# A change to a kernel

A Trainium2 kernel in raw Bass. Each change is traced through the code before it is run; then its result is given, and at the end why.

## The inputs

From the reference program:

~~~python
kernel_name = 'mk_conv_seq_d2_conv_nchw1024_r2_0e93b4'
~~~

The reference program's inputs, by name, type and shape:

~~~text
x: float32 [16, 512, 32, 32]
L0_conv_w1: float32 [32, 64, 144]
L0_conv_b1: float32 [2048]
L0_conv_w2: float32 [32, 16, 64]
L0_conv_b2: float32 [512]
L1_conv_theta_w: float32 [128, 512]
L1_conv_theta_b: float32 [128]
L1_conv_phi_w: float32 [128, 512]
L1_conv_phi_b: float32 [128]
L1_conv_g_w: float32 [128, 512]
L1_conv_g_b: float32 [128]
L1_conv_w_w: float32 [512, 128]
L1_conv_w_b: float32 [512]
L1_conv_bn_gamma: float32 [512]
L1_conv_bn_beta: float32 [512]
L1_conv_bn_mean: float32 [512]
L1_conv_bn_var: float32 [512]
~~~

## The kernel

This version passes the check below.

~~~python
import concourse.bass as bass
from concourse import mybir
from contextlib import ExitStack
F32 = mybir.dt.float32
F32R = mybir.dt.float32r
ALU = mybir.AluOpType
ACT = mybir.ActivationFunctionType
AX = mybir.AxisListType
P = 128
BATCH, CHANNELS, SIDE = 16, 512, 32
PIXELS = SIDE * SIDE
PITCH = SIDE + 2
PADDED = PITCH * PITCH
BLOCKS = CHANNELS // P
HALF = PIXELS // 2
HALF_ROWS = SIDE // 2
HIDDEN, MODEL_CH, WINDOW = 64, 16, 144
MODELS = 32
GROUPS = BLOCKS
PAIRS = 4
SLOTS = 2 * GROUPS
GROUP_CHUNKS = 9
SHIFTS = [(0, 0)] + [(r, c) for r in (-1, 0, 1) for c in (-1, 0, 1) if (r, c) != (0, 0)]
QBLOCKS = PIXELS // P
QUARTER = 2 * P
QUARTERS = PIXELS // QUARTER
ROWS_HELD = 4
ARRIVAL = (1, 3, 0, 2)
BY_VECTOR = 2
BN_EPS = 1e-5
def conv_attention(nc, x, w1_rows, w2_t, proj_t, ww, per_channel, out):
    with ExitStack() as ctx:
        def sb(name, shape, dt=F32):
            return ctx.enter_context(nc.sbuf_tensor(name, shape, dt))
        def sem(name):
            return ctx.enter_context(nc.semaphore(name))
        xp = sb("xp", [P, BLOCKS, PADDED])
        xp_hi = sb("xp_hi", [P, BLOCKS, PADDED], F32R)
        xp_lo = sb("xp_lo", [P, BLOCKS, PADDED], F32R)
        x1 = sb("x1", [P, BLOCKS, PIXELS])
        x1_hi = sb("x1_hi", [P, BLOCKS, PIXELS], F32R)
        x1_lo = sb("x1_lo", [P, BLOCKS, PIXELS], F32R)
        hidden = sb("hidden", [P, PAIRS, HALF])
        w_first = sb("w_first", [P, GROUPS, PAIRS, HIDDEN])
        w_last = sb("w_last", [P, GROUPS, PAIRS, HIDDEN])
        w_mid_hi = sb("w_mid_hi", [P, GROUPS, PAIRS, P], F32R)
        w_mid_lo = sb("w_mid_lo", [P, GROUPS, PAIRS, P], F32R)
        w2s = sb("w2s", [P, GROUPS * PAIRS, 2 * MODEL_CH])
        wp_hi = sb("wp_hi", [P, 3, BLOCKS, P], F32R)
        wp_lo = sb("wp_lo", [P, 3, BLOCKS, P], F32R)
        ww_hi = sb("ww_hi", [P, CHANNELS], F32R)
        ww_lo = sb("ww_lo", [P, CHANNELS], F32R)
        tp_hi = sb("tp_hi", [P, 2, PIXELS], F32R)
        tp_lo = sb("tp_lo", [P, 2, PIXELS], F32R)
        g_hi = sb("g_hi", [P, QBLOCKS, P], F32R)
        g_lo = sb("g_lo", [P, QBLOCKS, P], F32R)
        probs = sb("probs", [P, 2, PIXELS])
        pt_hi = sb("pt_hi", [P, QBLOCKS, QUARTER], F32R)
        pt_lo = sb("pt_lo", [P, QBLOCKS, QUARTER], F32R)
        y_hi = sb("y_hi", [P, QUARTER], F32R)
        y_lo = sb("y_lo", [P, QUARTER], F32R)
        ident = sb("ident", [P, P])
        columns = sb("columns", [P, per_channel.shape[1]])
        b1s, b2s, pbs = columns[:, 0:16], columns[:, 16:20], columns[:, 20:23]
        bn = columns[:, 23:43].rearrange("p (v k) -> p v k", v=5)
        inv = sb("inv", [P, BLOCKS])
        shift = sb("shift", [P, BLOCKS])
        bn_a = sb("bn_a", [P, BLOCKS])
        bn_b = sb("bn_b", [P, BLOCKS])
        neg_max = sb("neg_max", [P, 2])
        row_sum = sb("row_sum", [P, ROWS_HELD])
        row_inv = sb("row_inv", [P, ROWS_HELD])
        hidden_halves = hidden[:, :, :].rearrange("p q n -> p (q n)").rearrange("p (s n) -> p s n", s=2)
        softmax_rows = [probs[:, 0, :], probs[:, 1, :], hidden_halves[:, 0, :], hidden_halves[:, 1, :]]
        g_t = hidden_halves[:, 1, :]
        def stage(n, a):
            whole = isinstance(n, int) and n == 0
            return softmax_rows[a if whole else min(a, 2)]
        mid_raw = x1[:, 0:2, :].rearrange("p k n -> p (k n)").rearrange("p (g q m) -> p g q m", g=GROUPS, q=PAIRS)
        wp_raw = x1[:, 2:4, :].rearrange("p k n -> p (k n)")[:, 0:3 * BLOCKS * P].rearrange(
            "p (w k o) -> p w k o", w=3, k=BLOCKS)
        ww_raw = x1[:, 3, PIXELS - BLOCKS * P:PIXELS].rearrange("p (k o) -> p k o", k=BLOCKS)
        ps = ctx.enter_context(nc.psum_tensor("ps", [P, 8, HALF], F32))
        BANK_T, BANK_Y, BANK_DX = 4, 6, 7
        def y_bank(j):
            return BANK_Y + j % 2
        def z_bank(j, v):
            return y_bank(j + 1 - v)
        score_banks = [ps[:, 0:2, :], ps[:, 2:4, :]]
        def padded(t, k):
            return t[:, k, :].rearrange("p (h w) -> p h w", w=PITCH)
        padded_all = xp[:, :, :].rearrange("p k (h w) -> p k h w", w=PITCH)
        def shifted(t, chunk, half):
            dr, dc = SHIFTS[chunk // BLOCKS]
            r0 = 1 + dr + HALF_ROWS * half
            return padded(t, chunk % BLOCKS)[:, r0:r0 + HALF_ROWS, 1 + dc:1 + dc + SIDE]
        def inside(t, k):
            return padded(t, k)[:, 1:1 + SIDE, 1:1 + SIDE]
        w_mid_loaded = sem("w_mid_loaded")
        w_l0_loaded = sem("w_l0_loaded")
        w_l1_loaded = sem("w_l1_loaded")
        borders_zero = sem("borders_zero")
        w_mid_zero = sem("w_mid_zero")
        weights_zero = sem("weights_zero")
        ident_zero = sem("ident_zero")
        ident_ready = sem("ident_ready")
        w_mid_rounded = sem("w_mid_rounded")
        w_mid_split = sem("w_mid_split")
        wp_rounded = sem("wp_rounded")
        wp_split = sem("wp_split")
        bn_step = sem("bn_step")
        var_ready = sem("var_ready")
        std_ready = sem("std_ready")
        ww_scaled = sem("ww_scaled")
        ww_transposed = sem("ww_transposed")
        ww_rounded = sem("ww_rounded")
        ww_split = sem("ww_split")
        x_loaded = [sem(f"x_loaded_{a}") for a in range(BLOCKS)]
        xp_copied = sem("xp_copied")
        xp_rounded = sem("xp_rounded")
        xp_split_odd = sem("xp_split_odd")
        xp_split_even = sem("xp_split_even")
        hidden_summed = sem("hidden_summed")
        hidden_ready = sem("hidden_ready")
        dx_summed = sem("dx_summed")
        x1_ready = sem("x1_ready")
        x1_rounded = sem("x1_rounded")
        x1_split = sem("x1_split")
        projected = sem("projected")
        proj_biased = sem("proj_biased")
        tp_split = sem("tp_split")
        scored = sem("scored")
        max_found = sem("max_found")
        exp_done = sem("exp_done")
        inv_done = sem("inv_done")
        normalized = sem("normalized")
        transposed = sem("transposed")
        t_rounded = sem("t_rounded")
        t_split = sem("t_split")
        y_summed = sem("y_summed")
        y_rounded = sem("y_rounded")
        y_split = sem("y_split")
        z_summed = sem("z_summed")
        out_added = sem("out_added")
        stored = [sem("stored_0"), sem("stored_1")]
        TH, PH, G = 0, 1, 2
        PROJECTIONS = [(0, TH, 4), (0, PH, 5), (1, PH, 4), (0, G, 5), (1, G, 4), (1, TH, 6)]
        TP_ORDER = [p[:2] for p in PROJECTIONS if p[1] != G]
        def proj_step(half, w):
            return [p[:2] for p in PROJECTIONS].index((half, w))
        T_PER = 2 * (QBLOCKS + 1)
        block = ctx.enter_context(nc.Block())
        @block.sync
        def _(sp):
            def load_x(n, a):
                k = ARRIVAL[a]
                sp.dma_start(stage(n, a), x[n, k * P:(k + 1) * P, :]).then_inc(x_loaded[a], 16)
            def load_first_blocks(n):
                sp.wait_ge(transposed, (n - 1) * T_PER)
                load_x(n, 0)
                load_x(n, 1)
            def store_quarter(n, j):
                sp.wait_ge(out_added, n * 8 + 2 * j + 2)
                sp.dma_start(out[n, :, j * QUARTER:(j + 1) * QUARTER].rearrange("(k p) n -> p k n", p=P),
                             x1[:, :, j * QUARTER:(j + 1) * QUARTER]).then_inc(stored[j // 2], 16)
            def batch(n, has_next, has_second):
                if has_next:
                    sp.wait_ge(dx_summed, n * SLOTS + SLOTS)
                    load_x(n + 1, 2)
                    sp.wait_ge(xp_copied, (n + 1) * BLOCKS + 3)
                    load_x(n + 1, 3)
                for j in range(QUARTERS):
                    store_quarter(n, j)
                if has_second:
                    load_first_blocks(n + 2)
            load_x(0, 0)
            load_x(0, 1)
            rows = w1_rows.rearrange("(g r) d -> r g d", g=GROUPS)
            sp.wait_ge(w_mid_zero, 1)
            for q in range(PAIRS):
                at, cut = 2 * P * q, 32 * q + 16
                sp.dma_start(mid_raw[0:cut, :, q, 0:HIDDEN], rows[at + P:at + P + cut]).then_inc(w_mid_loaded, 16)
                sp.dma_start(mid_raw[cut:P, :, q, HIDDEN:P], rows[at + P + cut:at + 2 * P]).then_inc(w_mid_loaded, 16)
            load_x(0, 2)
            load_x(0, 3)
            sp.wait_ge(weights_zero, 1)
            for q in range(PAIRS):
                at = 2 * P * q
                sp.dma_start(w_first[32 * q:P, :, q, :], rows[at + 32 * q:at + P]).then_inc(w_l0_loaded, 16)
                sp.dma_start(w_last[0:32 * q + 32, :, q, :],
                             rows[at + 2 * P:at + 2 * P + 32 * q + 32]).then_inc(w_l0_loaded, 16)
            for half in range(2):
                sp.dma_start(w2s[half * HIDDEN:(half + 1) * HIDDEN, :, half * MODEL_CH:(half + 1) * MODEL_CH],
                             w2_t[half].rearrange("m d c -> d m c")).then_inc(w_l0_loaded, 16)
            sp.dma_start(columns[:, :], per_channel).then_inc(w_l0_loaded, 16)
            for w in range(3):
                sp.dma_start(wp_raw[:, w, :, :], proj_t[w].rearrange("(k p) o -> p k o", p=P)).then_inc(w_l1_loaded, 16)
            sp.dma_start(ww_raw, ww.rearrange("(k p) o -> p k o", p=P)).then_inc(w_l1_loaded, 16)
            sp.wait_ge(xp_copied, 2)
            load_x(1, 0)
            load_x(1, 1)
            with sp.Fori(0, BATCH - 2) as n:
                batch(n, True, True)
            batch(BATCH - 2, True, False)
            batch(BATCH - 1, False, False)
            for s in stored:
                sp.wait_ge(s, 16 * 2 * BATCH)
        W_MID_DMAS, W_L0_DMAS, W_L1_DMAS = 2 * PAIRS, 2 * PAIRS + 3, 4
        @block.tensor
        def _(pe):
            mm = nc.tensor.matmul
            def hidden_mid(n, s, q):
                half, grp = divmod(s, GROUPS)
                chunk = GROUP_CHUNKS * grp + 2 * q + 1
                if s > 0:
                    pe.wait_ge(hidden_ready, (n * SLOTS + s - 1) * PAIRS + q + 1)
                elif q < 2:
                    pe.wait_ge(xp_split_odd, n * BY_VECTOR + q + 1)
                if s == 1 and q == 0:
                    pe.wait_ge(xp_split_even, (n + 1) * (BLOCKS - BY_VECTOR))
                mid_hi, mid_lo = w_mid_hi[:, grp, q, :], w_mid_lo[:, grp, q, :]
                for i, (w, image) in enumerate(((mid_hi, xp_hi), (mid_hi, xp_lo), (mid_lo, xp_hi))):
                    mm(ps[:, q, :], w, shifted(image, chunk, half), start=(i == 0), stop=False, skip_group_check=True)
            def hidden_ends(n, s, q):
                half, grp = divmod(s, GROUPS)
                chunk = GROUP_CHUNKS * grp + 2 * q
                if s == 0 and q == 0:
                    pe.wait_ge(xp_copied, (n + 1) * BLOCKS)
                mm(ps[0:HIDDEN, q, :], w_first[:, grp, q, :], shifted(xp, chunk, half), start=False, stop=True,
                   skip_group_check=True)
                mm(ps[HIDDEN:P, q, :], w_last[:, grp, q, :], shifted(xp, chunk + 2, half), start=False, stop=True,
                   skip_group_check=True).then_inc(hidden_summed, 1)
            def dx(n, s):
                pe.wait_ge(hidden_ready, n * SLOTS * PAIRS + (s + 1) * PAIRS)
                if s > 0:
                    pe.wait_ge(x1_ready, n * SLOTS + s)
                elif not (isinstance(n, int) and n == 0):
                    pe.wait_ge(out_added, n * 8)
                for q in range(PAIRS):
                    last = mm(ps[32 * q:32 * q + 32, BANK_DX, :], w2s[:, (s % GROUPS) * PAIRS + q, :],
                              hidden[:, q, :], start=True, stop=True)
                last.then_inc(dx_summed, 1)
            def project(n, half, w):
                step = proj_step(half, w)
                bank = ps[:, PROJECTIONS[step][2], :]
                if step in (0, 2):
                    pe.wait_ge(x1_split, n * SLOTS + GROUPS * (half + 1))
                if 2 <= step < 5:
                    pe.wait_ge(tp_split, n * 4 + step - 1)
                cols = slice(half * HALF, (half + 1) * HALF)
                for k in range(BLOCKS):
                    mm(bank, wp_hi[:, w, k, :], x1_hi[:, k, cols], start=(k == 0), stop=False)
                    mm(bank, wp_hi[:, w, k, :], x1_lo[:, k, cols], start=False, stop=False)
                    last = mm(bank, wp_lo[:, w, k, :], x1_hi[:, k, cols], start=False, stop=(k == BLOCKS - 1))
                last.then_inc(projected, 1)
            def scores(n, i):
                if i == 0:
                    pe.wait_ge(tp_split, n * 4 + 3)
                if i == QBLOCKS // 2:
                    pe.wait_ge(tp_split, n * 4 + 4)
                if i >= 2:
                    pe.wait_ge(exp_done, n * QBLOCKS + i - 1)
                rows = slice(i * P, (i + 1) * P)
                for half in range(2):
                    bank, cols = ps[:, 2 * (i % 2) + half, :], slice(half * HALF, (half + 1) * HALF)
                    mm(bank, tp_hi[:, TH, rows], tp_hi[:, PH, cols], start=True, stop=False)
                    mm(bank, tp_hi[:, TH, rows], tp_lo[:, PH, cols], start=False, stop=False)
                    last = mm(bank, tp_lo[:, TH, rows], tp_hi[:, PH, cols], start=False, stop=True)
                last.then_inc(scored, 1)
            def transpose(n, tau):
                for u in range(2):
                    if tau == 0:
                        src = g_t
                        if u == 0:
                            pe.wait_ge(proj_biased, n * 6 + 5)
                    else:
                        if u == 0:
                            pe.wait_ge(normalized, n * QBLOCKS + tau)
                        pe.wait_ge(t_split, n * T_PER + 2 * (tau - 1) + u + 1)
                        src = softmax_rows[(tau - 1) % ROWS_HELD]
                    for v in range(4):
                        c = (4 * u + v) * P
                        last = nc.tensor.transpose(ps[:, BANK_T + u, v * P:(v + 1) * P], src[:, c:c + P], ident[:, :])
                    last.then_inc(transposed, 1)
            def attend(n, j):
                if j > 0:
                    pe.wait_ge(out_added, n * 8 + 2 * j - 1)
                bank = ps[:, y_bank(j), 0:QUARTER]
                for m in range(QBLOCKS):
                    if m % 4 == 0:
                        pe.wait_ge(t_split, n * T_PER + 2 * (2 * j + 2) + m // 4 + 1)
                    mm(bank, g_hi[:, m, :], pt_hi[:, m, :], start=(m == 0), stop=False)
                    mm(bank, g_hi[:, m, :], pt_lo[:, m, :], start=False, stop=False)
                    last = mm(bank, g_lo[:, m, :], pt_hi[:, m, :], start=False, stop=(m == QBLOCKS - 1))
                last.then_inc(y_summed, 1)
            def output(n, j, v):
                if v == 0:
                    pe.wait_ge(y_rounded, n * QUARTERS + j + 1)
                    if j > 0:
                        pe.wait_ge(out_added, n * 8 + 2 * j)
                places = [ps[:, z_bank(j, v), e * QUARTER:(e + 1) * QUARTER] for e in range(2)]
                for e in range(2):
                    c = slice((2 * v + e) * P, (2 * v + e + 1) * P)
                    mm(places[e], ww_hi[:, c], y_hi[:, :], start=(e == 0), stop=False, skip_group_check=True)
                    mm(places[e], ww_lo[:, c], y_hi[:, :], start=False, stop=False, skip_group_check=True)
                if v == 0:
                    pe.wait_ge(y_split, n * QUARTERS + j + 1)
                for e in range(2):
                    c = slice((2 * v + e) * P, (2 * v + e + 1) * P)
                    last = mm(places[e], ww_hi[:, c], y_lo[:, :], start=False, stop=True, skip_group_check=True)
                last.then_inc(z_summed, 1)
            def image_slot(n, s):
                for q in range(PAIRS):
                    hidden_mid(n, s, q)
                hidden_ends(n, s, 0)
                dx(n, s - 1)
                for q in range(1, PAIRS):
                    hidden_ends(n, s, q)
            def batch(n, has_next):
                project(n, 0, TH)
                dx(n, SLOTS - 1)
                project(n, 0, PH)
                project(n, 1, PH)
                project(n, 0, G)
                scores(n, 0)
                project(n, 1, G)
                scores(n, 1)
                transpose(n, 0)
                for i in range(QBLOCKS):
                    j = i // 2
                    if i % 2 == 0:
                        if i + 2 < QBLOCKS:
                            scores(n, i + 2)
                        elif has_next:
                            hidden_mid(n + 1, 0, 0)
                            hidden_mid(n + 1, 0, 1)
                        if j > 0:
                            attend(n, j - 1)
                        transpose(n, i + 1)
                        if i == 0:
                            project(n, 1, TH)
                    else:
                        if j > 0:
                            output(n, j - 1, 0)
                        if i + 2 < QBLOCKS:
                            scores(n, i + 2)
                        elif has_next:
                            hidden_mid(n + 1, 0, 2)
                            hidden_mid(n + 1, 0, 3)
                        transpose(n, i + 1)
                        if j > 0:
                            output(n, j - 1, 1)
                if has_next:
                    hidden_ends(n + 1, 0, 0)
                    hidden_ends(n + 1, 0, 1)
                attend(n, QUARTERS - 1)
                if has_next:
                    hidden_ends(n + 1, 0, 2)
                    hidden_ends(n + 1, 0, 3)
                output(n, QUARTERS - 1, 0)
                output(n, QUARTERS - 1, 1)
                if has_next:
                    for s in range(1, SLOTS):
                        image_slot(n + 1, s)
            pe.wait_ge(w_mid_split, 1)
            for q in range(PAIRS):
                hidden_mid(0, 0, q)
            pe.wait_ge(w_l0_loaded, 16 * W_L0_DMAS)
            for q in range(PAIRS):
                hidden_ends(0, 0, q)
            for s in range(1, GROUPS):
                pe.wait_ge(w_mid_split, s + 1)
                image_slot(0, s)
            pe.wait_ge(ident_ready, 1)
            pe.wait_ge(ww_scaled, BLOCKS)
            for k in range(BLOCKS):
                last = nc.tensor.transpose(ps[:, BANK_Y, k * P:(k + 1) * P], ww_raw[:, k, :], ident[:, :])
            last.then_inc(ww_transposed, 1)
            for s in range(GROUPS, SLOTS):
                image_slot(0, s)
            pe.wait_ge(wp_split, 1)
            pe.wait_ge(ww_split, 1)
            with pe.Fori(0, BATCH - 1) as n:
                batch(n, True)
            batch(BATCH - 1, False)
        @block.scalar
        def _(act):
            activation = nc.scalar.activation
            def relu(n, s, q):
                act.wait_ge(hidden_summed, n * SLOTS * PAIRS + s * PAIRS + q + 1)
                if q == 0 and s > 0:
                    act.wait_ge(dx_summed, n * SLOTS + s)
                grp = s % GROUPS
                activation(hidden[:, q, :], ps[:, q, :], ACT.Relu,
                           bias=b1s[:, grp * PAIRS + q:grp * PAIRS + q + 1]).then_inc(hidden_ready, 1)
            def round_x1(n, s):
                half, grp = divmod(s, GROUPS)
                act.wait_ge(x1_ready, n * SLOTS + s + 1)
                cols = slice(half * HALF, (half + 1) * HALF)
                nc.scalar.copy(x1_hi[:, grp, cols], x1[:, grp, cols]).then_inc(x1_rounded, 1)
            def bias_projection(n, half, w):
                step = proj_step(half, w)
                act.wait_ge(projected, n * 6 + step + 1)
                cols = slice(half * HALF, (half + 1) * HALF)
                if w == G:
                    act.wait_ge(dx_summed, n * SLOTS + SLOTS)
                dst = g_t[:, cols] if w == G else tp_hi[:, w, cols]
                activation(dst, ps[:, PROJECTIONS[step][2], :], ACT.Identity,
                           bias=pbs[:, w:w + 1]).then_inc(proj_biased, 1)
            def exp_rows(n, i):
                act.wait_ge(max_found, n * QBLOCKS + i + 1)
                if i < 3:
                    act.wait_ge(xp_copied, last_x_copied(n, i))
                else:
                    act.wait_ge(transposed, n * T_PER + 2 * (i - ROWS_HELD) + 4)
                e = slice(i % ROWS_HELD, i % ROWS_HELD + 1)
                activation(softmax_rows[i % ROWS_HELD], score_banks[i % 2], ACT.Exp,
                           bias=neg_max[:, i % 2:i % 2 + 1], accum_out=row_sum[:, e]).then_inc(exp_done, 1)
            def last_x_copied(n, i):
                if isinstance(n, int) and n == BATCH - 1:
                    return BATCH * BLOCKS
                return (n + 1) * BLOCKS + (i + 1 if i < 2 else BLOCKS)
            def round_transposed(n, tau):
                for u in range(2):
                    act.wait_ge(transposed, n * T_PER + 2 * tau + u + 1)
                    src = ps[:, BANK_T + u, :].rearrange("p (m n) -> p m n", m=4)
                    if tau == 0:
                        dst = g_hi[:, 4 * u:4 * u + 4, :]
                    else:
                        if u == 0 and tau >= 3 and tau % 2 == 1:
                            act.wait_ge(y_summed, n * QUARTERS + (tau - 1) // 2)
                        c = (tau - 1) % 2 * P
                        dst = pt_hi[:, 4 * u:4 * u + 4, c:c + P]
                    nc.scalar.copy(dst, src).then_inc(t_rounded, 1)
            def round_y(n, j):
                act.wait_ge(y_summed, n * QUARTERS + j + 1)
                if j > 0:
                    act.wait_ge(z_summed, n * 8 + 2 * j)
                nc.scalar.copy(y_hi[:, :], ps[:, y_bank(j), 0:QUARTER]).then_inc(y_rounded, 1)
            def round_image(n, a):
                act.wait_ge(xp_copied, n * BLOCKS + a + 1)
                nc.scalar.copy(xp_hi[:, ARRIVAL[a], :], xp[:, ARRIVAL[a], :]).then_inc(xp_rounded, 1)
            def image_slot(n, s):
                relu(n, s, 0)
                round_x1(n, s - 1)
                for q in range(1, PAIRS):
                    relu(n, s, q)
            def batch(n, has_next):
                bias_projection(n, 0, TH)
                round_x1(n, SLOTS - 1)
                bias_projection(n, 0, PH)
                if has_next:
                    round_image(n + 1, 0)
                bias_projection(n, 1, PH)
                if has_next:
                    round_image(n + 1, 1)
                bias_projection(n, 0, G)
                if has_next:
                    round_image(n + 1, 2)
                bias_projection(n, 1, G)
                exp_rows(n, 0)
                round_transposed(n, 0)
                exp_rows(n, 1)
                exp_rows(n, 2)
                for i in range(QBLOCKS):
                    j = i // 2
                    if i % 2 == 0 and j > 0:
                        if i + 2 < QBLOCKS:
                            exp_rows(n, i + 2)
                        round_y(n, j - 1)
                        round_transposed(n, i + 1)
                    else:
                        round_transposed(n, i + 1)
                        if i == 0:
                            bias_projection(n, 1, TH)
                        if 2 < i + 2 < QBLOCKS:
                            exp_rows(n, i + 2)
                    if i == 6 and has_next:
                        round_image(n + 1, 3)
                if has_next:
                    relu(n + 1, 0, 0)
                    relu(n + 1, 0, 1)
                round_y(n, QUARTERS - 1)
                if has_next:
                    relu(n + 1, 0, 2)
                    relu(n + 1, 0, 3)
                    for s in range(1, SLOTS):
                        image_slot(n + 1, s)
            round_image(0, 0)
            act.wait_ge(w_mid_loaded, 16 * W_MID_DMAS)
            for grp in range(GROUPS):
                nc.scalar.copy(w_mid_hi[:, grp, :, :], mid_raw[:, grp, :, :]).then_inc(w_mid_rounded, 1)
                if grp < BLOCKS - 1:
                    round_image(0, grp + 1)
            act.wait_ge(w_l0_loaded, 16 * W_L0_DMAS)
            for q in range(PAIRS):
                relu(0, 0, q)
            act.wait_ge(w_l1_loaded, 16 * W_L1_DMAS)
            nc.scalar.copy(wp_hi[:, :, :, :], wp_raw).then_inc(wp_rounded, 1)
            act.wait_ge(var_ready, 1)
            nc.scalar.sqrt(bn_b[:, :], bn_a[:, :]).then_inc(std_ready, 1)
            nc.scalar.preload_act_table(ACT.Exp)
            for s in range(1, GROUPS):
                image_slot(0, s)
            act.wait_ge(ww_transposed, 1)
            nc.scalar.copy(ww_hi[:, :], ps[:, BANK_Y, :]).then_inc(ww_rounded, 1)
            for s in range(GROUPS, SLOTS):
                image_slot(0, s)
            with act.Fori(0, BATCH - 1) as n:
                batch(n, True)
            batch(BATCH - 1, False)
        @block.vector
        def _(dve):
            stt = nc.vector.scalar_tensor_tensor
            def sum_x1(n, s):
                half, grp = divmod(s, GROUPS)
                dve.wait_ge(dx_summed, n * SLOTS + s + 1)
                image = inside(xp, grp)[:, half * HALF_ROWS:(half + 1) * HALF_ROWS, :]
                stt(out=x1[:, grp, half * HALF:(half + 1) * HALF].rearrange("p (h w) -> p h w", w=SIDE),
                    in0=ps[:, BANK_DX, :].rearrange("p (h w) -> p h w", w=SIDE), scalar=b2s[:, grp:grp + 1],
                    in1=image, op0=ALU.add, op1=ALU.add).then_inc(x1_ready, 1)
            def split_x1(n, s):
                half, grp = divmod(s, GROUPS)
                cols = slice(half * HALF, (half + 1) * HALF)
                dve.wait_ge(x1_rounded, n * SLOTS + s + 1)
                nc.vector.tensor_tensor(x1_lo[:, grp, cols], x1[:, grp, cols], x1_hi[:, grp, cols].bitcast(F32),
                                        ALU.subtract).then_inc(x1_split, 1)
            def split_projection(n, half, w):
                step = proj_step(half, w)
                dve.wait_ge(proj_biased, n * 6 + step + 1)
                cols = slice(half * HALF, (half + 1) * HALF)
                stt(out=tp_lo[:, w, cols], in0=ps[:, PROJECTIONS[step][2], :], scalar=pbs[:, w:w + 1],
                    in1=tp_hi[:, w, cols].bitcast(F32), op0=ALU.add, op1=ALU.subtract).then_inc(tp_split, 1)
            def copy_image(n, a):
                dve.wait_ge(x_loaded[a], (n + 1) * 16)
                nc.vector.tensor_copy(inside(xp, ARRIVAL[a]), stage(n, a).rearrange("p (h w) -> p h w", w=SIDE)
                                      ).then_inc(xp_copied, 1)
            def split_image(n, a):
                k = ARRIVAL[a]
                dve.wait_ge(xp_rounded, n * BLOCKS + a + 1)
                nc.vector.tensor_tensor(xp_lo[:, k, :], xp[:, k, :], xp_hi[:, k, :].bitcast(F32),
                                        ALU.subtract).then_inc(xp_split_odd, 1)
            def find_max(n, i):
                dve.wait_ge(scored, n * QBLOCKS + i + 1)
                nc.vector.tensor_reduce(neg_max[:, i % 2:i % 2 + 1], score_banks[i % 2], op=ALU.max, axis=AX.XY,
                                        negate=True).then_inc(max_found, 1)
            def invert_sum(n, i):
                e = slice(i % ROWS_HELD, i % ROWS_HELD + 1)
                dve.wait_ge(exp_done, n * QBLOCKS + i + 1)
                nc.vector.reciprocal(row_inv[:, e], row_sum[:, e]).then_inc(inv_done, 1)
            def split_transposed(n, tau):
                for u in range(2):
                    dve.wait_ge(t_rounded, n * T_PER + 2 * tau + u + 1)
                    src = ps[:, BANK_T + u, :].rearrange("p (m n) -> p m n", m=4)
                    if tau == 0:
                        hi, lo = (t[:, 4 * u:4 * u + 4, :] for t in (g_hi, g_lo))
                    else:
                        c = (tau - 1) % 2 * P
                        hi, lo = (t[:, 4 * u:4 * u + 4, c:c + P] for t in (pt_hi, pt_lo))
                    nc.vector.tensor_tensor(lo, src, hi.bitcast(F32), ALU.subtract).then_inc(t_split, 1)
            def split_y(n, j):
                dve.wait_ge(y_rounded, n * QUARTERS + j + 1)
                nc.vector.tensor_tensor(y_lo[:, :], ps[:, y_bank(j), 0:QUARTER], y_hi[:, :].bitcast(F32),
                                        ALU.subtract).then_inc(y_split, 1)
            def add_out(n, j, v):
                dve.wait_ge(z_summed, n * 8 + 2 * j + v + 1)
                for e in range(2):
                    k = 2 * v + e
                    place = x1[:, k, j * QUARTER:(j + 1) * QUARTER]
                    last = stt(out=place, in0=ps[:, z_bank(j, v), e * QUARTER:(e + 1) * QUARTER],
                               scalar=shift[:, k:k + 1], in1=place, op0=ALU.add, op1=ALU.add)
                last.then_inc(out_added, 1)
            def batch(n, has_next):
                split_projection(n, 0, TH)
                sum_x1(n, SLOTS - 1)
                split_x1(n, SLOTS - 1)
                if has_next:
                    dve.wait_ge(hidden_summed, (n + 1) * SLOTS * PAIRS)
                    copy_image(n + 1, 0)
                split_projection(n, 0, PH)
                if has_next:
                    copy_image(n + 1, 1)
                    split_image(n + 1, 0)
                    copy_image(n + 1, 2)
                split_projection(n, 1, PH)
                if has_next:
                    split_image(n + 1, 1)
                    copy_image(n + 1, 3)
                find_max(n, 0)
                invert_sum(n, 0)
                find_max(n, 1)
                split_transposed(n, 0)
                find_max(n, 2)
                invert_sum(n, 1)
                split_transposed(n, 1)
                split_projection(n, 1, TH)
                for i in range(1, QBLOCKS):
                    j = i // 2
                    if i + 1 < QBLOCKS:
                        invert_sum(n, i + 1)
                    if i % 2 == 1 and j > 0:
                        add_out(n, j - 1, 0)
                    if i + 2 < QBLOCKS:
                        find_max(n, i + 2)
                    if i % 2 == 0 and j > 0:
                        split_y(n, j - 1)
                    split_transposed(n, i + 1)
                    if i % 2 == 1 and j > 0:
                        add_out(n, j - 1, 1)
                split_y(n, QUARTERS - 1)
                add_out(n, QUARTERS - 1, 0)
                add_out(n, QUARTERS - 1, 1)
                if has_next:
                    dve.wait_ge(stored[0], (n + 1) * 32)
                    for s in range(GROUPS):
                        sum_x1(n + 1, s)
                        split_x1(n + 1, s)
                    dve.wait_ge(stored[1], (n + 1) * 32)
                    for s in range(GROUPS, SLOTS - 1):
                        sum_x1(n + 1, s)
                        split_x1(n + 1, s)
            nc.vector.memset(mid_raw, 0.0).then_inc(w_mid_zero, 1)
            dve.wait_ge(borders_zero, 1)
            copy_image(0, 0)
            copy_image(0, 1)
            split_image(0, 0)
            def split_w_mid(grp):
                dve.wait_ge(w_mid_rounded, grp + 1)
                nc.vector.tensor_tensor(w_mid_lo[:, grp, :, :], mid_raw[:, grp, :, :],
                                        w_mid_hi[:, grp, :, :].bitcast(F32), ALU.subtract).then_inc(w_mid_split, 1)
            split_w_mid(0)
            split_image(0, 1)
            copy_image(0, 2)
            copy_image(0, 3)
            for grp in range(1, GROUPS):
                split_w_mid(grp)
            dve.wait_ge(wp_rounded, 1)
            nc.vector.tensor_tensor(wp_lo[:, :, :, :], wp_raw, wp_hi[:, :, :, :].bitcast(F32),
                                    ALU.subtract).then_inc(wp_split, 1)
            steps = [0]
            def chain(instruction):
                steps[0] += 1
                instruction.then_inc(bn_step, 1)
                dve.wait_ge(bn_step, steps[0])
            WB, GAMMA, BETA, MEAN, VAR = range(5)
            tt, ts = nc.vector.tensor_tensor, nc.vector.tensor_scalar
            dve.wait_ge(w_l0_loaded, 16 * W_L0_DMAS)
            dve.wait_ge(w_l1_loaded, 16 * W_L1_DMAS)
            ts(bn_a[:, :], bn[:, VAR, :], BN_EPS, None, ALU.add).then_inc(var_ready, 1)
            dve.wait_ge(std_ready, 1)
            chain(nc.vector.reciprocal(inv[:, :], bn_b[:, :]))
            chain(tt(bn_b[:, :], inv[:, :], inv[:, :], ALU.mult))
            chain(tt(bn_b[:, :], bn_b[:, :], bn_a[:, :], ALU.mult))
            chain(ts(bn_b[:, :], bn_b[:, :], -0.5, 1.5, ALU.mult, ALU.add))
            chain(tt(inv[:, :], inv[:, :], bn_b[:, :], ALU.mult))
            chain(tt(inv[:, :], inv[:, :], bn[:, GAMMA, :], ALU.mult))
            chain(tt(shift[:, :], bn[:, WB, :], bn[:, MEAN, :], ALU.subtract))
            chain(tt(shift[:, :], shift[:, :], inv[:, :], ALU.mult))
            chain(tt(shift[:, :], shift[:, :], bn[:, BETA, :], ALU.add))
            for k in range(BLOCKS):
                ts(ww_raw[:, k, :], ww_raw[:, k, :], inv[:, k:k + 1], None, ALU.mult).then_inc(ww_scaled, 1)
            for s in range(GROUPS - 1):
                sum_x1(0, s)
                split_x1(0, s)
            dve.wait_ge(ww_rounded, 1)
            tt(ww_lo[:, :], ps[:, BANK_Y, :], ww_hi[:, :].bitcast(F32), ALU.subtract).then_inc(ww_split, 1)
            for s in range(GROUPS - 1, SLOTS - 1):
                sum_x1(0, s)
                split_x1(0, s)
            with dve.Fori(0, BATCH - 1) as n:
                batch(n, True)
            batch(BATCH - 1, False)
        @block.gpsimd
        def _(pool):
            def normalize(n, i):
                pool.wait_ge(inv_done, n * QBLOCKS + i + 1)
                rows, e = softmax_rows[i % ROWS_HELD], slice(i % ROWS_HELD, i % ROWS_HELD + 1)
                nc.gpsimd.tensor_tensor(rows, rows, row_inv[:, e].to_broadcast([P, PIXELS]),
                                        ALU.mult).then_inc(normalized, 1)
            def split_image(n, a):
                k = ARRIVAL[a]
                pool.wait_ge(xp_rounded, n * BLOCKS + a + 1)
                nc.gpsimd.tensor_tensor(xp_lo[:, k, :], xp[:, k, :], xp_hi[:, k, :].bitcast(F32),
                                        ALU.subtract).then_inc(xp_split_even, 1)
            def batch(n, has_next):
                if has_next:
                    split_image(n + 1, 2)
                normalize(n, 0)
                for i in range(1, QBLOCKS):
                    normalize(n, i)
                if has_next:
                    split_image(n + 1, 3)
            for edge in (padded_all[:, :, 0:PITCH:PITCH - 1, :], padded_all[:, :, 1:1 + SIDE, 0:PITCH:PITCH - 1]):
                last = nc.gpsimd.memset(edge, 0.0)
            last.then_inc(borders_zero, 1)
            nc.gpsimd.memset(w_first[:, :, :, :], 0.0)
            nc.gpsimd.memset(w_last[:, :, :, :], 0.0)
            nc.gpsimd.memset(w2s[:, :, :], 0.0).then_inc(weights_zero, 1)
            nc.gpsimd.memset(ident[:, :], 0.0).then_inc(ident_zero, 1)
            pool.wait_ge(ident_zero, 1)
            nc.gpsimd.affine_select(out=ident[:, :], in_=ident[:, :], compare_op=ALU.not_equal, fill=1.0, base=0,
                                    pattern=[[-1, P]], channel_multiplier=1).then_inc(ident_ready, 1)
            split_image(0, 2)
            split_image(0, 3)
            with pool.Fori(0, BATCH - 1) as n:
                batch(n, True)
            batch(BATCH - 1, False)
def kernel(x, L0_conv_w1, L0_conv_b1, L0_conv_w2, L0_conv_b2, L1_conv_theta_w, L1_conv_theta_b, L1_conv_phi_w,
           L1_conv_phi_b, L1_conv_g_w, L1_conv_g_b, L1_conv_w_w, L1_conv_w_b, L1_conv_bn_gamma, L1_conv_bn_beta,
           L1_conv_bn_mean, L1_conv_bn_var):
    import numpy as np
    import concourse.bacc as bacc
    from concourse.bass_utils import run_bass_kernel_spmd
    x = np.asarray(x)
    arrays = {
        "x": x.reshape(BATCH, CHANNELS, PIXELS),
        "w1_rows": np.asarray(L0_conv_w1).transpose(0, 2, 1).reshape(MODELS * WINDOW, HIDDEN),
        "w2_t": np.asarray(L0_conv_w2).transpose(0, 2, 1).reshape(MODELS // 2, 2, HIDDEN, MODEL_CH).transpose(1, 0, 2, 3),
        "proj_t": np.stack([np.asarray(w).T for w in (L1_conv_theta_w, L1_conv_phi_w, L1_conv_g_w)]),
        "ww": np.asarray(L1_conv_w_w),
        "per_channel": np.concatenate([np.asarray(v).reshape(-1, P) for v in (
            L0_conv_b1, L0_conv_b2, L1_conv_theta_b, L1_conv_phi_b, L1_conv_g_b, L1_conv_w_b, L1_conv_bn_gamma,
            L1_conv_bn_beta, L1_conv_bn_mean, L1_conv_bn_var)]).T,
    }
    arrays = {name: np.ascontiguousarray(a) for name, a in arrays.items()}
    nc = bacc.Bacc("TRN2", target_bir_lowering=False, num_devices=1)
    aps = {name: nc.dram_tensor(f"in_{name}", a.shape, mybir.dt.from_np(a.dtype), kind="ExternalInput").ap()
           for name, a in arrays.items()}
    out = nc.dram_tensor("out", (BATCH, CHANNELS, PIXELS), F32, kind="ExternalOutput").ap()
    conv_attention(nc, out=out, **aps)
    r = run_bass_kernel_spmd(nc, [{f"in_{name}": a for name, a in arrays.items()}], core_ids=[0])
    return r.results[0]["out"].reshape(x.shape)
~~~

## The check

Each version is built for the chip and then run in the instruction-level simulator with its race detector on. The run must end, and the outputs must be finite and agree with the reference within bounds. A version can fail by a data race, a semaphore race, a deadlock, NaN or inf, wrong values, a read of memory that it has not written, or a refusal by the build. The simulator fills memory that was never written with NaN and refuses most reads of bytes that still belong to an earlier tile. The race detector takes semaphore waits and drains, with what follows from them, as order. Queue order serves between TensorE's matmuls and transposes, except in the row-tile case below; on another engine it does not order a compute instruction's write after an earlier compute instruction's read, whatever the distance. It also counts as data races, when nothing orders them, two engines on one PSUM bank and 32-partition quadrant, reads included; two matmuls from different row tiles of one tiling mode into one bank and quadrant; and two Pool instructions in which different Q7 cores both read or both write the same 16 partitions, the cores being counted from each operand's start partition. A wait on an engine's compute instruction covers its earlier compute instructions. Most reads of SBUF or PSUM bytes last written under another tensor's name are refused, padding included.

## Change 1, to the kernel above

~~~diff
--- before.py
+++ after.py
@@ -27,7 +27,11 @@
 ROWS_HELD = 4
 ARRIVAL = (1, 3, 0, 2)
 BY_VECTOR = 2
+BAND = 32
+STACK_ROWS = 3 * BAND
 BN_EPS = 1e-5
+def pair_order(s):
+    return (0, 1, 2, 3) if s == 0 else (0, 3, 1, 2)
 def conv_attention(nc, x, w1_rows, w2_t, proj_t, ww, per_channel, out):
     with ExitStack() as ctx:
         def sb(name, shape, dt=F32):
@@ -50,13 +54,9 @@
         wp_lo = sb("wp_lo", [P, 3, BLOCKS, P], F32R)
         ww_hi = sb("ww_hi", [P, CHANNELS], F32R)
         ww_lo = sb("ww_lo", [P, CHANNELS], F32R)
-        tp_hi = sb("tp_hi", [P, 2, PIXELS], F32R)
-        tp_lo = sb("tp_lo", [P, 2, PIXELS], F32R)
-        g_hi = sb("g_hi", [P, QBLOCKS, P], F32R)
-        g_lo = sb("g_lo", [P, QBLOCKS, P], F32R)
+        w_stack = sb("w_stack", [STACK_ROWS, GROUPS, 3, HIDDEN], F32R)
+        arena = sb("arena", [P, 10 * PIXELS], F32R)
         probs = sb("probs", [P, 2, PIXELS])
-        pt_hi = sb("pt_hi", [P, QBLOCKS, QUARTER], F32R)
-        pt_lo = sb("pt_lo", [P, QBLOCKS, QUARTER], F32R)
         y_hi = sb("y_hi", [P, QUARTER], F32R)
         y_lo = sb("y_lo", [P, QUARTER], F32R)
         ident = sb("ident", [P, P])
@@ -70,6 +70,23 @@
         neg_max = sb("neg_max", [P, 2])
         row_sum = sb("row_sum", [P, ROWS_HELD])
         row_inv = sb("row_inv", [P, ROWS_HELD])
+        def in_arena(at, blocks, cols):
+            return arena[:, at * PIXELS:at * PIXELS + blocks * cols].rearrange("p (b c) -> p b c", b=blocks)
+        tp_hi, tp_lo = in_arena(0, 2, PIXELS), in_arena(2, 2, PIXELS)
+        pt_hi, pt_lo = in_arena(4, QBLOCKS, QUARTER), in_arena(6, QBLOCKS, QUARTER)
+        g_hi, g_lo = in_arena(8, QBLOCKS, P), in_arena(9, QBLOCKS, P)
+        BANDS = (slice(0, BAND), slice(P - BAND, P))
+        LOW, HIGH = 0, 1
+        def stack_index(grp, band):
+            return 2 * ((grp - 1) % GROUPS) + band
+        def stack_of(grp, band):
+            at = stack_index(grp, band) * PADDED
+            return arena[0:STACK_ROWS, at:at + PADDED]
+        def stack_block(grp):
+            return (GROUP_CHUNKS * grp + 2) % BLOCKS
+        STACKS_IN_TP = 3
+        assert STACKS_IN_TP * PADDED <= 4 * PIXELS
+        assert 2 * GROUPS * PADDED <= 10 * PIXELS
         hidden_halves = hidden[:, :, :].rearrange("p q n -> p (q n)").rearrange("p (s n) -> p s n", s=2)
         softmax_rows = [probs[:, 0, :], probs[:, 1, :], hidden_halves[:, 0, :], hidden_halves[:, 1, :]]
         g_t = hidden_halves[:, 1, :]
@@ -77,6 +94,8 @@
             whole = isinstance(n, int) and n == 0
             return softmax_rows[a if whole else min(a, 2)]
         mid_raw = x1[:, 0:2, :].rearrange("p k n -> p (k n)").rearrange("p (g q m) -> p g q m", g=GROUPS, q=PAIRS)
+        w_stack_raw = x1[0:STACK_ROWS, 0, 0:3 * GROUPS * HIDDEN].rearrange(
+            "p (g v d) -> p g v d", g=GROUPS, v=3)
         wp_raw = x1[:, 2:4, :].rearrange("p k n -> p (k n)")[:, 0:3 * BLOCKS * P].rearrange(
             "p (w k o) -> p w k o", w=3, k=BLOCKS)
         ww_raw = x1[:, 3, PIXELS - BLOCKS * P:PIXELS].rearrange("p (k o) -> p k o", k=BLOCKS)
@@ -90,14 +109,17 @@
         def padded(t, k):
             return t[:, k, :].rearrange("p (h w) -> p h w", w=PITCH)
         padded_all = xp[:, :, :].rearrange("p k (h w) -> p k h w", w=PITCH)
-        def shifted(t, chunk, half):
+        def shifted_in(image, chunk, half):
             dr, dc = SHIFTS[chunk // BLOCKS]
             r0 = 1 + dr + HALF_ROWS * half
-            return padded(t, chunk % BLOCKS)[:, r0:r0 + HALF_ROWS, 1 + dc:1 + dc + SIDE]
+            return image.rearrange("p (h w) -> p h w", w=PITCH)[:, r0:r0 + HALF_ROWS, 1 + dc:1 + dc + SIDE]
+        def shifted(t, chunk, half):
+            return shifted_in(t[:, chunk % BLOCKS, :], chunk, half)
         def inside(t, k):
             return padded(t, k)[:, 1:1 + SIDE, 1:1 + SIDE]
         w_mid_loaded = sem("w_mid_loaded")
         w_l0_loaded = sem("w_l0_loaded")
+        w_stack_loaded = sem("w_stack_loaded")
         w_l1_loaded = sem("w_l1_loaded")
         borders_zero = sem("borders_zero")
         w_mid_zero = sem("w_mid_zero")
@@ -106,6 +128,9 @@
         ident_ready = sem("ident_ready")
         w_mid_rounded = sem("w_mid_rounded")
         w_mid_split = sem("w_mid_split")
+        w_stack_zero = sem("w_stack_zero")
+        w_stack_rounded = sem("w_stack_rounded")
+        w_stack_split = sem("w_stack_split")
         wp_rounded = sem("wp_rounded")
         wp_split = sem("wp_split")
         bn_step = sem("bn_step")
@@ -120,6 +145,7 @@
         xp_rounded = sem("xp_rounded")
         xp_split_odd = sem("xp_split_odd")
         xp_split_even = sem("xp_split_even")
+        stacked = [sem(f"stacked_{g}") for g in range(GROUPS)]
         hidden_summed = sem("hidden_summed")
         hidden_ready = sem("hidden_ready")
         dx_summed = sem("dx_summed")
@@ -196,6 +222,11 @@
             for w in range(3):
                 sp.dma_start(wp_raw[:, w, :, :], proj_t[w].rearrange("(k p) o -> p k o", p=P)).then_inc(w_l1_loaded, 16)
             sp.dma_start(ww_raw, ww.rearrange("(k p) o -> p k o", p=P)).then_inc(w_l1_loaded, 16)
+            sp.wait_ge(w_stack_zero, 1)
+            for part in range(3):
+                place = w_stack_raw[part * BAND:(part + 1) * BAND]
+                sp.dma_start(place[:, :, 2, :], rows[2 * P:2 * P + BAND]).then_inc(w_stack_loaded, 16)
+                sp.dma_start(place[:, :, 0, :], rows[7 * P - BAND:7 * P]).then_inc(w_stack_loaded, 16)
             sp.wait_ge(xp_copied, 2)
             load_x(1, 0)
             load_x(1, 1)
@@ -213,10 +244,10 @@
                 half, grp = divmod(s, GROUPS)
                 chunk = GROUP_CHUNKS * grp + 2 * q + 1
                 if s > 0:
-                    pe.wait_ge(hidden_ready, (n * SLOTS + s - 1) * PAIRS + q + 1)
+                    pe.wait_ge(hidden_ready, (n * SLOTS + s - 1) * PAIRS + pair_order(s - 1).index(q) + 1)
                 elif q < 2:
                     pe.wait_ge(xp_split_odd, n * BY_VECTOR + q + 1)
-                if s == 1 and q == 0:
+                if s == 1 and q == pair_order(0)[0]:
                     pe.wait_ge(xp_split_even, (n + 1) * (BLOCKS - BY_VECTOR))
                 mid_hi, mid_lo = w_mid_hi[:, grp, q, :], w_mid_lo[:, grp, q, :]
                 for i, (w, image) in enumerate(((mid_hi, xp_hi), (mid_hi, xp_lo), (mid_lo, xp_hi))):
@@ -230,6 +261,21 @@
                    skip_group_check=True)
                 mm(ps[HIDDEN:P, q, :], w_last[:, grp, q, :], shifted(xp, chunk + 2, half), start=False, stop=True,
                    skip_group_check=True).then_inc(hidden_summed, 1)
+            def hidden_stacked(n, s):
+                half, grp = divmod(s, GROUPS)
+                if s <= GROUPS:
+                    pe.wait_ge(stacked[grp], (n + 1) * 6 * 16)
+                w = w_stack[:, grp, :, :].rearrange("p v d -> p (v d)")
+                for q, band, chunk, w_cols in ((0, LOW, 2, w[:, HIDDEN:3 * HIDDEN]), (3, HIGH, 6, w[:, 0:2 * HIDDEN])):
+                    mm(ps[:, q, :], w_cols, shifted_in(stack_of(grp, band), GROUP_CHUNKS * grp + chunk, half),
+                       start=False, stop=False, skip_group_check=True)
+            def hidden_outer(n, s):
+                half, grp = divmod(s, GROUPS)
+                chunk = GROUP_CHUNKS * grp
+                mm(ps[0:HIDDEN, 0, :], w_first[:, grp, 0, :], shifted(xp, chunk, half), start=False, stop=True,
+                   skip_group_check=True).then_inc(hidden_summed, 1)
+                mm(ps[HIDDEN:P, 3, :], w_last[:, grp, 3, :], shifted(xp, chunk + GROUP_CHUNKS - 1, half),
+                   start=False, stop=True, skip_group_check=True).then_inc(hidden_summed, 1)
             def dx(n, s):
                 pe.wait_ge(hidden_ready, n * SLOTS * PAIRS + (s + 1) * PAIRS)
                 if s > 0:
@@ -310,12 +356,13 @@
                     last = mm(places[e], ww_hi[:, c], y_lo[:, :], start=False, stop=True, skip_group_check=True)
                 last.then_inc(z_summed, 1)
             def image_slot(n, s):
-                for q in range(PAIRS):
+                for q in pair_order(s - 1):
                     hidden_mid(n, s, q)
-                hidden_ends(n, s, 0)
+                hidden_stacked(n, s)
+                hidden_outer(n, s)
                 dx(n, s - 1)
-                for q in range(1, PAIRS):
-                    hidden_ends(n, s, q)
+                hidden_ends(n, s, 1)
+                hidden_ends(n, s, 2)
             def batch(n, has_next):
                 project(n, 0, TH)
                 dx(n, SLOTS - 1)
@@ -368,6 +415,7 @@
             pe.wait_ge(w_l0_loaded, 16 * W_L0_DMAS)
             for q in range(PAIRS):
                 hidden_ends(0, 0, q)
+            pe.wait_ge(w_stack_split, 1)
             for s in range(1, GROUPS):
                 pe.wait_ge(w_mid_split, s + 1)
                 image_slot(0, s)
@@ -387,7 +435,7 @@
         def _(act):
             activation = nc.scalar.activation
             def relu(n, s, q):
-                act.wait_ge(hidden_summed, n * SLOTS * PAIRS + s * PAIRS + q + 1)
+                act.wait_ge(hidden_summed, (n * SLOTS + s) * PAIRS + pair_order(s).index(q) + 1)
                 if q == 0 and s > 0:
                     act.wait_ge(dx_summed, n * SLOTS + s)
                 grp = s % GROUPS
@@ -441,10 +489,12 @@
                 act.wait_ge(xp_copied, n * BLOCKS + a + 1)
                 nc.scalar.copy(xp_hi[:, ARRIVAL[a], :], xp[:, ARRIVAL[a], :]).then_inc(xp_rounded, 1)
             def image_slot(n, s):
-                relu(n, s, 0)
+                order = pair_order(s)
+                relu(n, s, order[0])
+                relu(n, s, order[1])
                 round_x1(n, s - 1)
-                for q in range(1, PAIRS):
-                    relu(n, s, q)
+                relu(n, s, order[2])
+                relu(n, s, order[3])
             def batch(n, has_next):
                 bias_projection(n, 0, TH)
                 round_x1(n, SLOTS - 1)
@@ -495,6 +545,8 @@
             act.wait_ge(w_l0_loaded, 16 * W_L0_DMAS)
             for q in range(PAIRS):
                 relu(0, 0, q)
+            act.wait_ge(w_stack_loaded, 6 * 16)
+            nc.scalar.copy(w_stack[:, :, :, :], w_stack_raw).then_inc(w_stack_rounded, 1)
             act.wait_ge(w_l1_loaded, 16 * W_L1_DMAS)
             nc.scalar.copy(wp_hi[:, :, :, :], wp_raw).then_inc(wp_rounded, 1)
             act.wait_ge(var_ready, 1)
@@ -632,8 +684,14 @@
             split_image(0, 1)
             copy_image(0, 2)
             copy_image(0, 3)
-            for grp in range(1, GROUPS):
+            split_w_mid(1)
+            nc.vector.memset(w_stack_raw, 0.0).then_inc(w_stack_zero, 1)
+            for grp in range(2, GROUPS):
                 split_w_mid(grp)
+            dve.wait_ge(w_stack_rounded, 1)
+            middle = slice(BAND, 2 * BAND)
+            nc.vector.tensor_tensor(w_stack[middle], w_stack_raw[middle], w_stack[middle].bitcast(F32),
+                                    ALU.subtract).then_inc(w_stack_split, 1)
             dve.wait_ge(wp_rounded, 1)
             nc.vector.tensor_tensor(wp_lo[:, :, :, :], wp_raw, wp_hi[:, :, :, :].bitcast(F32),
                                     ALU.subtract).then_inc(wp_split, 1)
@@ -682,6 +740,20 @@
                 pool.wait_ge(xp_rounded, n * BLOCKS + a + 1)
                 nc.gpsimd.tensor_tensor(xp_lo[:, k, :], xp[:, k, :], xp_hi[:, k, :].bitcast(F32),
                                         ALU.subtract).then_inc(xp_split_even, 1)
+            def stack(n, first, last):
+                for grp in (1, 2, 3, 0):
+                    for band in (LOW, HIGH):
+                        if not first <= stack_index(grp, band) < last:
+                            continue
+                        k = stack_block(grp)
+                        a = ARRIVAL.index(k)
+                        if a < BY_VECTOR:
+                            pool.wait_ge(xp_split_odd, n * BY_VECTOR + a + 1)
+                        else:
+                            pool.wait_ge(xp_split_even, n * (BLOCKS - BY_VECTOR) + a - BY_VECTOR + 1)
+                        for part, image in enumerate((xp_hi, xp_hi, xp_lo)):
+                            pool.dma_start(stack_of(grp, band)[part * BAND:(part + 1) * BAND, :],
+                                           image[BANDS[band], k, :]).then_inc(stacked[grp], 16)
             def batch(n, has_next):
                 if has_next:
                     split_image(n + 1, 2)
@@ -689,7 +761,11 @@
                 for i in range(1, QBLOCKS):
                     normalize(n, i)
                 if has_next:
+                    pool.wait_ge(scored, (n + 1) * QBLOCKS)
+                    stack(n + 1, 0, STACKS_IN_TP)
                     split_image(n + 1, 3)
+                    pool.wait_ge(y_summed, (n + 1) * QUARTERS)
+                    stack(n + 1, STACKS_IN_TP, 2 * GROUPS)
             for edge in (padded_all[:, :, 0:PITCH:PITCH - 1, :], padded_all[:, :, 1:1 + SIDE, 0:PITCH:PITCH - 1]):
                 last = nc.gpsimd.memset(edge, 0.0)
             last.then_inc(borders_zero, 1)
@@ -702,6 +778,7 @@
                                     pattern=[[-1, P]], channel_multiplier=1).then_inc(ident_ready, 1)
             split_image(0, 2)
             split_image(0, 3)
+            stack(0, 0, 2 * GROUPS)
             with pool.Fori(0, BATCH - 1) as n:
                 batch(n, True)
             batch(BATCH - 1, False)
~~~

### Trace

1. The hunks, in order.
- Constants `BAND = 32`, `STACK_ROWS = 96`, and `pair_order(s)`: (0,1,2,3) for s = 0, else (0,3,1,2).
- `tp_*`, `g_*`, `pt_*` are removed as tensors. New are `w_stack` [96,4,3,64] F32R and `arena` [128,10240] F32R.
- Views of `arena`: tp 0..4096, pt 4096..8192, g 8192..10240, and eight stacks of 1156 columns on partitions 0:96.
- `w_stack_raw` is `x1[0:96, 0, 0:768]`, inside `mid_raw`.
- `shifted_in` is split out of `shifted`.
- New semaphores: `w_stack_loaded`, `w_stack_zero`, `w_stack_rounded`, `w_stack_split`, `stacked[0..3]`.
- SP: six DMAs into `w_stack_raw` after `w_stack_zero`.
- PE: new `hidden_ready` counts, `hidden_stacked`, `hidden_outer` on banks 0 and 3, a reordered `image_slot`, a wait on `w_stack_split`.
- ACT: new `hidden_summed` counts, reordered relus, a copy into `w_stack`.
- DVE: memset of `w_stack_raw` after `split_w_mid(1)`, subtract on `w_stack[32:64]`.
- Pool: `stack` DMAs from `xp_hi`/`xp_lo` into `arena`.

2. Space. The removed tensors held 2+2+1+1+2+2 = 10 blocks of 1024 columns, the same as `arena`. Growth is `w_stack`, 3072 bytes. Bytes per partition: xp three times 55488; x1 three times 49152; hidden 8192; w_first, w_last 8192; w_mid 16384; w2s 2048; wp 12288; ww 4096; w_stack 3072; arena 40960; probs 8192; y 2048; ident 512; columns 172; small vectors 104. Sum 210900. The Trainium skill, "SBUF — State Buffer", gives about 208 KiB usable. About 1,900 bytes remain, enough for alignment on about 30 tensors. It fits narrowly.

3. The DVE memset. It writes `x1[0:96, 0, 0:768]`. `mid_raw` flattens `x1[:, 0:2]` to 2048 columns, 512 per group: group 0 is columns 0:512 and group 1 is 512:1024 of block 0. The memset thus covers group 0 and half of group 1. Their readers:
- ACT copies into `w_mid_hi` for groups 0 and 1. `split_w_mid(1)` runs `dve.wait_ge(w_mid_rounded, grp + 1)`, value 2, before the memset. Ordered.
- DVE `split_w_mid(0)` and `split_w_mid(1)` read `mid_raw[:, grp]` as `in0`.

4. Does anything order the memset after those DVE reads? The sequence is `split_w_mid(1)`, then `nc.vector.memset(w_stack_raw, 0.0)`, with no wait between. `split_w_mid(1)` raises `w_mid_split` to 2, but only PE waits on that semaphore; DVE never does. The waits DVE has passed before the memset are `borders_zero`, `x_loaded`, `xp_rounded` ≥ 2 and `w_mid_rounded` ≥ 2. These come from Pool, DMA and ACT, and ACT has waited only on `xp_copied` and `w_mid_loaded`. None is issued after `split_w_mid(1)` and follows from its completion. The check does not take queue order on VectorE as ordering a write after an earlier read. The read of columns 512:768, partitions 0:96, by `split_w_mid(1)` and the memset of the same bytes are unordered: a data race, independent of schedule. The SP DMAs into `w_stack_raw` wait on `w_stack_zero`, which as a wait on the memset covers earlier DVE instructions, so they are clean.

5. For contrast, the earlier reuse of `x1`: `sum_x1(0, 0)` writes over `mid_raw` after `dx_summed` ≥ 1, which PE raises after `w_mid_split` ≥ 2, and after the `bn_step` chain waits. Now it also needs `w_stack_raw` read: ACT's copy is covered by `w_stack_rounded`, DVE's subtract by the later `chain` waits. Closed.

6. Prologue deadlock? PE slot 0 needs `w_mid_split` ≥ 1 and `w_l0_loaded`. ACT runs relu(0,0,0..3), then waits `w_stack_loaded` ≥ 96. SP issues those six DMAs after `w_stack_zero`, which needs only `w_mid_rounded` ≥ 2. DVE waits `w_stack_rounded`, raises `w_stack_split`, PE proceeds. No cycle. Six DMAs at 16 give 96 = `6 * 16`.

7. Arithmetic. The windows are 144 rows; group g covers 8 models, 9 chunks. For q = 0, `w_last` held rows 256:288, partitions 0:32 of chunk 2, output 64:128. `place[:, :, 2, :]` loads `rows[256:288]`; `w[:, 64:192]` is v = 1 (zero) then v = 2, so it lands on outputs 64:128. For q = 3, `w_first` held rows 768+96:896 = 864:896, equal to `7*P - BAND : 7*P`, partitions 96:128 of chunk 6; `w[:, 0:128]` is v = 0 then zero. Chunks 9g+2 and 9g+6 share a block modulo 4, matching `stack_block`. Weights by band are hi, lo, hi, against images hi, hi, lo: the three-term product. `hidden_outer` supplies chunk 9g on bank 0 and 9g+8 on bank 3. Values agree.

8. Counts. PE raises `hidden_summed` in order q = 0, 3, 1, 2 for s > 0, four per slot, matching `pair_order(s).index(q) + 1`. For s = 1: waits 5, 6, 7, 8 for q = 0, 3, 1, 2. `hidden_ready` follows the same order; `hidden_mid(n, 2, 3)` waits (4n·8/4 aside) (8n+1)·4 + 2, the second relu of slot 1. `hidden_summed` for bank 0 is raised after both stacked matmuls and bank 0's last write. Could relu(s, 3) be blocked by `dx`? `dx(n, s-1)` follows `hidden_outer` and needs only slot s-1 relus. relu(s, 0) comes first and waits `dx_summed` ≥ 8n+s, protecting all of `hidden`.

9. `stacked[grp]`: two bands of three DMAs per batch, 96. Waits occur at s = 1, 2, 3, 4 for groups 1, 2, 3, 0, at (n+1)·96, the full count. Group 2 has indices 2 and 3, split across both `stack` calls, still six in total. Next-batch DMAs come after `scored`, later on PE than these waits.

10. Arena reuse. Stacks 0..2 end at 3468 ≤ 4096. Pool waits `scored` ≥ (n+1)·8, the last tp reads. Stacks 3..7 span 3468..9248, over tp_lo, pt and g; `y_summed` ≥ (n+1)·4 covers the last `attend`. In reverse, tp writes wait `projected`, which PE raises after slot 7's stacked matmuls; pt and g writes wait on later PE work. The stack DMAs' reads of `xp_hi` finish before `stacked`, then PE, `hidden_summed`, `xp_copied`, `round_image`. Blocks: group 1 uses k = 3 (a = 1), group 2 k = 0 (a = 2), group 3 k = 1 (a = 0), group 0 k = 2 (a = 3), each with its split wait. PE's `image_slot(n+1, 1)` follows the last `attend`, so no cycle.

11. Legality. The Trainium skill, "DMA: Bandwidth & Descriptors", states that a float32r destination always casts and that casting needs GpSimd; the stack DMAs are issued from Pool. The DVE subtract has both inputs starting at partition 32. The stacked matmuls contract 96 rows from partition 0; how the checker classes that row tile against the 128-row matmuls into the same bank, the Trainium skill does not say.

12. Weighing. The race of step 4 is certain on every schedule and lies in the prologue, before any stacked matmul or stack reuse. The narrow space margin and the 96-row operand are possible build refusals that the printed lines do not show. The forecast is a build that succeeds and a run stopped by the write-after-read race between `split_w_mid(1)` and the memset of `w_stack_raw`.

Verdict before the run: it fails with a data race (chance of passing: 10 in 100).

### Result

The version failed with a data race.

~~~text
RaceCondition: Single-core race (core 0)
WRITE(x1) without proper synchronization with prior op READ(x1) which is DVE instruction #5, but this WRITE is only synchronized with DVE instructions through #3.
Prior Instruction I-2268 : DVE TensorTensor wait:S[w_mid_rounded]>=1 out=[dt.float32r@w_mid_lo_set:[[2048, 128], [1, 512]]] in=[dt.float32@x1_set:[[4096, 128], [1, 512]], dt.float32@w_mid_hi_set:[[2048, 128], [1, 512]]] op=AluOpType.subtract  update:S[w_mid_split]++1
Current Instruction I-2277 : DVE Memset out=[dt.float32@x1_set:[[4096, 96], [1, 768]]] mode=Const constant=0  update:S[w_stack_zero]++1
~~~

## Trying a fix

Step 4 found this race. DVE instruction #5, waiting `w_mid_rounded` ≥ 1, is `split_w_mid(0)`; the memset is synchronized only through #3. `split_w_mid(1)` is exposed alike. A DVE wait for `w_mid_split` ≥ 2 before the memset covers both reads.

~~~diff
--- before.py
+++ after.py
@@ -686,4 +686,5 @@
             copy_image(0, 3)
             split_w_mid(1)
+            dve.wait_ge(w_mid_split, 2)
             nc.vector.memset(w_stack_raw, 0.0).then_inc(w_stack_zero, 1)
             for grp in range(2, GROUPS):
~~~

The two increments of `w_mid_split` come from the two subtracts already issued, so the wait ends without help from another engine and orders both reads before the memset. The later increments follow the wait on DVE, so the count is not raced. No bytes are added. What remains is a second fault in the stack DMAs, the shared `arena` or the 96-row matmuls that this early race hid; the waits there trace as closed. Chance of passing: 86 in 100.

The patched version passed the check.

The pass confirms that the wait orders the memset after both reads, and that the arena, the stack DMAs and the 96-row matmuls hold no fault that this check finds. Those hunks were not tested alone, and the patched version was not run on a chip. The patch cures the fault and keeps the whole change. The memset reads nothing that the subtracts produce; the wait is there only to put their reads before its write.

## Why change 1 failed

The check's rule decides: off TensorE, queue order does not order a compute instruction's write after an earlier compute instruction's read, whatever the distance. Before the change no memset stood between the `mid_raw` reads and the next write there. That write, `sum_x1(0, 0)`, came after the `bn_step` chain waits and `dx_summed` ≥ 1.

Harm on a chip is unsettled: the Trainium skill, "VectorE: DVE Perf Modes", gives measurements of stale same-engine reads after writes, which is the opposite order.

The trace in hindsight. Step 4 decided it. Steps 4 and 12 named `split_w_mid(1)` as the partner; the message reports `split_w_mid(0)`, listed in step 3, from the same cause. Step 6 is false in "needs only `w_mid_rounded` ≥ 2": the memset also stands behind `borders_zero`, all four `x_loaded` at 16 and `xp_rounded` ≥ 2; no cycle follows. Step 8 is false in "needs only slot s-1 relus": `dx(n, s-1)` also waits for `x1_ready` ≥ 8n+s-1 when s > 1, and for `out_added` ≥ 8n when s = 1 and n > 0. Neither depends on a relu of slot s, so its conclusion stands. Its aside "(4n·8/4 aside)" means nothing; the count (8n+1)·4 + 2 is right. Step 2's alignment allowance was a guess; the build accepted the space. The question that step 11 left open is answered for this check: the patched version passed with the 96-row matmuls beside the 128-row ones in banks 0 and 3.

To carry over. When a change stages new data in bytes of a buffer that earlier instructions of the same non-TensorE engine read, list every such reader and check that a wait or a drain orders the new write after the last of them. The wait may be on the last reader's semaphore, on that of a later compute instruction of the same engine, or on another engine that had waited for one of these. Of this engine's own instructions, a wait on another engine covers only those that the other engine had already waited for, directly or through a third, and the compute instructions before them.
